# Segment-specific piece sizes for the per-type edge lists, with the first segment's list writes reordered

A Trainium2 kernel in raw Bass, reviewed for correctness before it was run.

## The reference

~~~python
import numpy as np
import jax
import jax.numpy as jnp
def _softmax(x, axis=-1):
    return jax.nn.softmax(x, axis=axis)
def _gelu(x):
    return jax.nn.gelu(x, approximate=True)
def _silu(x):
    return jax.nn.silu(x)
def _sigmoid(x):
    return jax.nn.sigmoid(x)
def _layernorm(x, axis=-1, eps=1e-05):
    m = jnp.mean(x, axis=axis, keepdims=True)
    v = jnp.var(x, axis=axis, keepdims=True)
    return (x - m) / jnp.sqrt(v + eps)
def _scatter_add(tgt, idx, src, axis=0):
    return tgt.at[idx].add(src)
def _segment_sum(src, seg, n):
    return jax.ops.segment_sum(src, seg, n)
kernel_name = 'mk_gnn_preln_d1_gnn_r64_b75b6d'
def setup_inputs(seed: int=0):
    np.random.seed(seed)
    _w = jnp.asarray
    def _rec_inputs():
        import jax
        import jax.numpy as jnp
        _gk = jax.random.key(seed)
        x = -0.000202 + 1 * jax.random.normal(jax.random.fold_in(_gk, 1), (100000, 128), jnp.float32)
        src = jax.random.randint(jax.random.fold_in(_gk, 2), (50000,), 0, 100000, jnp.int32)
        dst = jax.random.randint(jax.random.fold_in(_gk, 3), (50000,), 0, 100000, jnp.int32)
        _o = jnp.argsort(dst, stable=True)
        src = src[_o]
        dst = dst[_o]
        edge_type_4 = jax.random.randint(jax.random.fold_in(_gk, 12), (50000,), 0, 4, jnp.int32)
        return (x, src, dst, edge_type_4)
    x, src, dst, edge_type_4 = _rec_inputs()
    def _L0_gnn_setup():
        import jax, jax.numpy as jnp
        import numpy as np
        N_NODES = 50000
        N_EDGES = 10000
        HIDDEN = 128
        EDGE_TYPES = 4
        key = jax.random.key(seed)
        ks = jax.random.split(key, 12)
        H, T = (HIDDEN, EDGE_TYPES)
        s1 = 1.0 / np.sqrt(2 * H)
        s2 = 1.0 / np.sqrt(H)
        return {'x': jax.random.normal(ks[0], (N_NODES, H), dtype=jnp.float32), 'edge_index': jax.random.randint(ks[1], (2, N_EDGES), 0, N_NODES, dtype=jnp.int64), 'edge_type': jax.random.randint(ks[2], (N_EDGES,), 0, T, dtype=jnp.int64), 'W1': jax.random.uniform(ks[3], (T, 2 * H, H), jnp.float32, -s1, s1), 'b1': jax.random.uniform(ks[4], (T, H), jnp.float32, -s1, s1), 'W2': jax.random.uniform(ks[5], (T, H, H), jnp.float32, -s2, s2), 'b2': jax.random.uniform(ks[6], (T, H), jnp.float32, -s2, s2), 'W_ih': jax.random.uniform(ks[7], (3 * H, H), jnp.float32, -s2, s2), 'W_hh': jax.random.uniform(ks[8], (3 * H, H), jnp.float32, -s2, s2), 'b_ih': jax.random.uniform(ks[9], (3 * H,), jnp.float32, -s2, s2), 'b_hh': jax.random.uniform(ks[10], (3 * H,), jnp.float32, -s2, s2)}
    _L0_gnn_all = _L0_gnn_setup()
    _L0_gnn_in = {k: v for k, v in _L0_gnn_all.items() if k in ('W1', 'b1', 'W2', 'b2', 'W_ih', 'W_hh', 'b_ih', 'b_hh')}
    del _L0_gnn_all
    return {'x': x, 'src': src, 'dst': dst, 'edge_type_4': edge_type_4, 'L0_gnn_W1': _L0_gnn_in['W1'], 'L0_gnn_b1': _L0_gnn_in['b1'], 'L0_gnn_W2': _L0_gnn_in['W2'], 'L0_gnn_b2': _L0_gnn_in['b2'], 'L0_gnn_W_ih': _L0_gnn_in['W_ih'], 'L0_gnn_W_hh': _L0_gnn_in['W_hh'], 'L0_gnn_b_ih': _L0_gnn_in['b_ih'], 'L0_gnn_b_hh': _L0_gnn_in['b_hh']}
def reference(x, src, dst, edge_type_4, L0_gnn_W1, L0_gnn_b1, L0_gnn_W2, L0_gnn_b2, L0_gnn_W_ih, L0_gnn_W_hh, L0_gnn_b_ih, L0_gnn_b_hh):
    import jax
    import jax.numpy as jnp
    def _L0_gnn_ref(x, edge_index, edge_type, W1, b1, W2, b2, W_ih, W_hh, b_ih, b_hh):
        import jax, jax.numpy as jnp
        import numpy as np
        N_NODES = 50000
        N_EDGES = 10000
        HIDDEN = 128
        EDGE_TYPES = 4
        num_nodes = x.shape[0]
        src, dst = (edge_index[0], edge_index[1])
        msg_input = jnp.concatenate([x[src], x[dst]], axis=1)
        n_types = W1.shape[0]
        msgs = jnp.zeros((msg_input.shape[0], x.shape[1]), dtype=x.dtype)
        for t in range(n_types):
            h = jax.nn.relu(msg_input @ W1[t] + b1[t])
            m = h @ W2[t] + b2[t]
            msgs = msgs + jnp.where((edge_type == t)[:, None], m, jnp.zeros((), x.dtype))
        agg = jax.ops.segment_sum(msgs, dst, num_segments=num_nodes)
        gi = agg @ W_ih.T + b_ih
        gh = x @ W_hh.T + b_hh
        i_r, i_z, i_n = jnp.split(gi, 3, axis=1)
        h_r, h_z, h_n = jnp.split(gh, 3, axis=1)
        r = jax.nn.sigmoid(i_r + h_r)
        z = jax.nn.sigmoid(i_z + h_z)
        n = jnp.tanh(i_n + r * h_n)
        return (1.0 - z) * n + z * x
    edge_index = jnp.stack([src, dst])
    h = jnp.maximum(_layernorm(x, axis=-1), 0.0)
    x = x + _L0_gnn_ref(h, edge_index, edge_type_4, L0_gnn_W1, L0_gnn_b1, L0_gnn_W2, L0_gnn_b2, L0_gnn_W_ih, L0_gnn_W_hh, L0_gnn_b_ih, L0_gnn_b_hh)
    return x
_drawn_inputs = setup_inputs
def setup_inputs(seed=0):
    import zlib
    import numpy as np
    out = dict(_drawn_inputs(seed))
    spreads = {}
    factors = {'L0_gnn_b1': 27.024, 'L0_gnn_b2': 6.062, 'L0_gnn_b_hh': 4.909, 'L0_gnn_b_ih': 2.683}
    for name, (base, spread) in spreads.items():
        noise = np.random.default_rng([zlib.crc32(name.encode()), seed]).standard_normal(out[name].shape)
        drawn = base * np.exp(spread * noise) if base else spread * noise
        out[name] = jnp.asarray(drawn.astype(out[name].dtype))
    for name, factor in factors.items():
        out[name] = (out[name] * factor).astype(out[name].dtype)
    return out
~~~

## The kernel before

This version passed the check below.

Parts that the change does not touch are left out, as marked.

~~~python
from contextlib import ExitStack
import concourse.bass as bass
from concourse import mybir
F32 = mybir.dt.float32
F32R = mybir.dt.float32r
I32 = mybir.dt.int32
ALU = mybir.AluOpType
ACT = mybir.ActivationFunctionType
AX_X = mybir.AxisListType.X
P = 128
D = 128
TYPES = 4
TILES = 4
GROUP = TILES * P
HALF = GROUP // 2
WIN = 64
EPS = 1e-5
RSQRT_SEED = 0x5F3759DF
CAP_TILES = 102
CAP = CAP_TILES * P
UNITS = 2 * CAP_TILES
PITCH = 272
ROW = 2 * D + 1
TAG = 2 * D
UNROLL = 8
HEAD = 64
LAG = 20
AHEAD = 7
MARGIN = 5
PIECES = (32, 16, 8)
LONGEST = PIECES[0]
VALUE_BITS = 17
KEY_ONE = 1 << 29
PICK_OPS = 22
SPAN = (1 << 12) - 1
WRITE_FROM = 16
WRITE_EVERY = 4
WRITE_HEAD = 112
LIST_HEAD = 128
LN_COLS = 32
LN_ROOTS = 12
def groups_of(rows):
    return -(-rows // GROUP)
def due(value):
    return not isinstance(value, int) or value > 0
def within(g, count):
    return not isinstance(g, int) or 0 <= g < count
def uses(g, slot, ring, inc):
    return (g - slot) * (inc // ring) + inc
def pipeline(nc, eng, last, loop_end, step, head=HEAD):
    for i in range(0, head):
        step(i, i % UNROLL)
    with nc.Fori(head, loop_end - UNROLL + 1, UNROLL, engines=[eng.engine], hint_back_edge=True) as i:
        for j in range(UNROLL):
            step(i + j, j)
    for i in range(loop_end, last + 1):
        step(i, i % UNROLL)
def gnn_layer(nc, x, edge_rows, dst_cols, dst_flat, types, W1, b1, W2, b2, WihT, WhhT, b_ih, b_hh, out):
    NODES = x.shape[0]
    NG = groups_of(NODES)
    EG = edge_rows.shape[1]
    ECOLS = EG * TILES
    EROWS = ECOLS * P
    SEGMENTS = -(-ECOLS // P)
    BOUNDS = 2 * NG
    BP = BOUNDS // 4
    LAST = NG - 1 + LAG + 2
    LOOP_END = (UNITS - 2) // UNROLL * UNROLL
    JUNK = TYPES * CAP
    WRITES = SEGMENTS * TYPES * 2 * len(PIECES)
    lists = nc.dram_tensor("lists", (JUNK + WRITES * P * LONGEST, 2), I32, kind="Internal").ap()
    DENSE = TYPES * CAP
    MROWS = DENSE + NG * GROUP
    messages = nc.dram_tensor("messages", (MROWS, PITCH), F32, kind="Internal").ap()
    node_sums = nc.dram_tensor("node_sums", (NG * GROUP + P, D), F32, kind="Internal").ap()
    starts_dram = nc.dram_tensor("starts", (P * 16,), I32, kind="Internal").ap()
    ctx = ExitStack()
    with ctx:
        def sb(name, shape, dt=F32):
            return ctx.enter_context(nc.sbuf_tensor(name, shape, dt))
        def sem(name):
            return ctx.enter_context(nc.semaphore(name))
# ... lines 83 to 110 left out
        is_type = sb("is_type", [P, TYPES, ECOLS], F32R)
        list_rows = sb("list_rows", [P, SEGMENTS, len(PIECES), 2, TYPES], I32)
        picks = sb("picks", [P, (SEGMENTS - 1) * TYPES, 2, 2 * LONGEST], I32)
        rows_now = sb("rows_now", [P, UNROLL, 2, 2], I32)
        bound_i = sb("bound_i", [P, 4], I32)
# ... lines 116 to 202 left out
        ROW_COLS = 2 * len(PIECES) * TYPES
# ... lines 204 to 239 left out
        bank = [ctx.enter_context(nc.psum_tensor(f"bank{b}", [P, GROUP], F32)) for b in range(8)]
# ... lines 241 to 301 left out
        l_gated = sem("l_gated")
        l_left = [sem(f"l_left{n}") for n in range(2)]
        l_listed = [[sem(f"l_listed{k}_{pair_}") for pair_ in range(2)] for k in range(SEGMENTS)]
        l_loaded = [sem(f"l_loaded{s}") for s in range(UNROLL)]
        e_gathered = [sem(f"e_gathered{s}") for s in range(UNROLL)]
# ... lines 307 to 347 left out
        N_WEIGHTS = 8
        N_SPLITS = 3
        NODE_TILES = NG * TILES
        LN_LAST = max(UNITS, NG - 1 + LAG - 8)
        LN_END = LN_LAST
        GENERAL_STEP = 16
        CHECK_STEP = 14
        block = ctx.enter_context(nc.Block())
        TAIL = NODES - (NG - 1) * GROUP
        parts = [(k, min(P, TAIL - k * P)) for k in range(TILES) if TAIL > k * P]
        def unit_rows(table, q, pair_):
            two = table[2 * pair_ * CAP:2 * (pair_ + 1) * CAP, :].rearrange("(t c) w -> c t w", t=2)
            return two[bass.ds((q - pair_) * (P // 2), P), :, :]
        def segment_of(q):
            return min(SEGMENTS - 1, -(-(q // 2 + 1 + MARGIN) // (P // TILES)) - 1)
        seg_rows = [min(P, ECOLS - k * P) for k in range(SEGMENTS)]
        @block.sync
        def _(sp):
# ... lines 366 to 375 left out
            sp.wait_ge(s_spread, 1)
            sp.dma_start(lists[0:TYPES * CAP, :].rearrange("(p c) k -> p (c k)", p=P), spread_rows).then_inc(s_padded, 16)
            sp.dma_start(w1[:], W1.rearrange("t (k p) o -> p t k o", p=P)).then_inc(s_weights, 16)
            sp.dma_start(w2[:], W2.rearrange("t p o -> p t o")).then_inc(s_weights, 16)
            sp.dma_start(wih[:], WihT).then_inc(s_weights, 16)
            sp.dma_start(whh[:], WhhT).then_inc(s_weights, 16)
            sp.dma_start(bih[:], b_ih).then_inc(s_weights, 16)
            sp.dma_start(bhh[:], b_hh).then_inc(s_weights, 16)
            sp.dma_start(b1_cols[:], b1.rearrange("t p -> p t"), allow_slow_non_contiguous=True).then_inc(s_weights, 16)
            sp.dma_start(b2_two[:], b2.rearrange("(a t) o -> a (t o)", a=1).to_broadcast([P, TYPES * D])
                         ).then_inc(s_weights, 16)
            def load_rows(q, m):
                s = m % UNROLL
                sp.dma_start(rows_now[:, s], unit_rows(lists, q, m % 2)).then_inc(l_loaded[s], 16)
            def wait_listed(k, pair_):
                sp.wait_ge(l_listed[k][pair_], 2 * len(PIECES) * 16)
            for q in range(2):
                wait_listed(0, q)
                load_rows(q, q)
            for n in range(2):
                sp.dma_start(pairs[:, n, :], dst_flat[n:n + EROWS].rearrange("(p c) -> p c", p=P)
                             ).then_inc(s_pairs, 16)
            def starts_and_general(i):
                if i == 7:
                    sp.wait_ge(s_starts_i, 1)
                    sp.dma_start(starts_dram.rearrange("(p c) -> p c", p=P), starts_i[:]).then_inc(s_starts_out, 16)
                    sp.wait_ge(s_starts_out, 16)
                    for n in range(2):
                        sp.dma_start(starts_two[:, n, :], starts_dram[4 * n:4 * n + 16 * BP]
                                     .rearrange("(p c) -> p c", p=BP)).then_inc(s_starts_two, 16)
                    sp.dma_start(starts[:], starts_dram[0:4 * BOUNDS].rearrange("(a n) -> a n", a=1)
# ... lines 407 to 428 left out
            def step(i, m):
# ... lines 430 to 437 left out
                if isinstance(i, int) and i == LIST_HEAD - 1:
                    for k in range(segment_of(q) + 1, SEGMENTS):
                        for pair_ in range(2):
                            wait_listed(k, pair_)
                if isinstance(i, int):
                    starts_and_general(i)
                g, s = i - LAG + 2, (m - LAG + 2) % 4
                if within(g, NG):
# ... lines 446 to 449 left out
                    if isinstance(g, int):
                        for q in range(0 if g == 0 else min(g + AHEAD, UNITS), min(g + AHEAD + 1, UNITS)):
                            sp.wait_ge(e_stored[q % UNROLL], uses(q, q % UNROLL, UNROLL, 16))
                    else:
                        q, qs = g + AHEAD, (m - LAG + 2 + AHEAD) % UNROLL
                        sp.wait_ge(e_stored[qs], uses(q, qs, UNROLL, 16))
# ... lines 456 to 466 left out
            for s in range(4):
                last = (NG - 1 - s) // 4 * 4 + s
                extra = 16 * (len(parts) - 1) if last == NG - 1 else 0
                sp.wait_ge(n_stored[s], uses(last, s, 4, 16) + extra)
        @block.gpsimd
        def _(pool):
            G = nc.gpsimd
            G.iota(iota_i[:], pattern=[[1, HALF]], base=0, channel_multiplier=0)
            G.iota(part_i[:], pattern=[[0, 1]], base=0, channel_multiplier=1)
            G.iota(spread_rows.rearrange("p (a n k) -> p a n k", a=3, k=2), pattern=[[0, 3], [1, TYPES * CAP // P // 3], [0, 2]],
                   base=0, channel_multiplier=0).then_inc(s_spread, 1)
            G.iota(spare_i[:, 0:SEGMENTS * ROW_COLS], pattern=[[P * LONGEST, SEGMENTS * ROW_COLS]], base=JUNK,
                   channel_multiplier=LONGEST)
            G.iota(list_base_i, pattern=[[CAP, TYPES]], base=0, channel_multiplier=0)
            G.iota(base_i[:], pattern=[[HALF, 2 * NG]], base=0, channel_multiplier=0)
            G.iota(bound_i[:], pattern=[[HALF, 4]], base=0, channel_multiplier=4 * HALF)
            G.iota(limit_i[:], pattern=[[0, 16]], base=(AHEAD + 1) // 2 * P, channel_multiplier=P)
            G.iota(bound_line_i, pattern=[[HALF, 4 * P]], base=0, channel_multiplier=0)
            G.memset(three_halves[:], 1.5)
            G.memset(g_power[:], -0.5).then_inc(s_iota, 1)
            def write_half(h):
                job, side = h // 2, h % 2
                k, t = job // TYPES, job % TYPES
                rows = slice(0, seg_rows[k])
                source = (picks_0[rows, t, side, :] if k == 0 else picks[rows, job - TYPES, side, :])
                for z, size in enumerate(PIECES):
                    at = 2 * (LONGEST - size) if side else 0
                    written = l_listed[k][t // 2] if side else l_left[job % 2]
                    G.indirect_dma_start(lists, bass.IndirectOffsetOnAxis(ap=list_rows[rows, k, z, side, t:t + 1], axis=0),
                                         source[:, at:at + 2 * size], None).then_inc(written, 16)
            def wait_half(h):
                job, side = h // 2, h % 2
                pool.wait_ge(s_pick, PICK_OPS * (job + 1))
                pool.wait_ge(s_rowed, 1 if job < TYPES else SEGMENTS)
                if side:
                    pool.wait_ge(l_left[job % 2], (job // 2 + 1) * len(PIECES) * 16)
            def gather(q, m, ends_):
                s = m % UNROLL
                for end in ends_:
                    for t in range(2):
                        G.indirect_dma_start(e_x[:, s, 2 * end + t, :], None, x,
                                             bass.IndirectOffsetOnAxis(ap=rows_now[:, s, t, end:end + 1], axis=0)
                                             ).then_inc(e_gathered[s], 16)
            def transfers_may_start(turn):
                pool.wait_ge(l_gated, turn)
                G.tensor_tensor(gate_word[:, 0:1], g_power[0:1, 0:1], g_power[0:1, 0:1], ALU.add).then_inc(l_gated, 1)
            def general_sums():
                pool.wait_ge(s_general, 1)
                with pool.If(pool.value_load(general[:], min_val=0, max_val=1) > 0):
                    pool.wait_ge(g_cleared, 16 * (NODE_TILES + 1))
                    G.tensor_tensor(gate_word[:, 1:2], g_power[0:1, 0:1], g_power[0:1, 0:1], ALU.add).then_inc(g_gated, 1)
                    with pool.Fori(0, ECOLS) as c:
                        pool.wait_ge(g_indexed, c + 1)
                        pool.wait_ge(g_gated, 3 * c + 1)
                        G.tensor_tensor(gate_word[:, 1:2], g_power[0:1, 0:1], g_power[0:1, 0:1], ALU.add).then_inc(g_gated, 1)
                        for end in range(2):
# ... lines 523 to 525 left out
                        G.indirect_dma_start(g_sum, None, node_sums,
                                             bass.IndirectOffsetOnAxis(ap=g_idx[:, 2:3], axis=0)).then_inc(g_fetched, 16)
                        pool.wait_ge(g_vared, c + 1)
                        G.tensor_tensor(g_rstd[:], g_var[:], g_power[:], ALU.pow).then_inc(g_rooted, 1)
                        pool.wait_ge(g_summed, c + 1)
                        pool.wait_ge(g_gated, 3 * c + 2)
                        G.tensor_tensor(gate_word[:, 1:2], g_power[0:1, 0:1], g_power[0:1, 0:1], ALU.add).then_inc(g_gated, 1)
                        G.indirect_dma_start(node_sums, bass.IndirectOffsetOnAxis(ap=g_idx[:, 2:3], axis=0),
                                             g_sum, None).then_inc(g_scattered, 16)
                        pool.wait_ge(g_scattered, 16 * c + 16)
                        pool.wait_ge(g_gated, 3 * c + 3)
                        G.tensor_tensor(gate_word[:, 1:2], g_power[0:1, 0:1], g_power[0:1, 0:1], ALU.add).then_inc(g_gated, 1)
            pool.wait_ge(s_iota, 1)
            G.tensor_tensor(gate_word[:, 0:1], g_power[0:1, 0:1], g_power[0:1, 0:1], ALU.add).then_inc(l_gated, 1)
            pool.wait_ge(s_padded, 16)
            for h in range(2 * TYPES):
                wait_half(h)
                transfers_may_start(h + 1)
                write_half(h)
            def relative_tags(g, m):
                s = m % 4
                if not within(g, NG):
                    return
                if isinstance(g, int) and g == 0:
                    pool.wait_ge(s_bases, 1)
                pool.wait_ge(n_windowed[s], uses(g, s, 4, 128))
                if due(g - 1):
                    pool.wait_ge(n_seled, g - 1)
                G.tensor_tensor(n_rel[:, s % 2, :].rearrange("p (h k) -> p h k", h=2),
                                n_win[:, s, :, TAG].bitcast(F32).rearrange("p (h k) -> p h k", h=2),
                                base[:, bass.ds(2 * g, 2)].unsqueeze(2).to_broadcast([P, 2, 2]), ALU.add).then_inc(n_reled, 1)
            def inverse_roots(i, m):
                first = i - 5
                if m % 4 != 1 or not within(first, LN_END):
                    return
                slot = (m - 5) % UNROLL // 4
                made = [0]
                def linked(ins, count=1):
                    made[0] += count
                    ins.then_inc(ln_ops, count)
                    pool.wait_ge(ln_ops, first * (LN_ROOTS // 4) + made[0])
                pool.wait_ge(ln_seeded, first + 4)
                for old, new in ((root, root2), (root2, root), (root, None)):
                    linked(G.tensor_tensor(root_t[:], old[:], old[:], ALU.mult))
                    linked(G.tensor_tensor(root_u[:], root_t[:], half_var[:], ALU.mult))
                    linked(G.tensor_tensor(root_t[:], three_halves[:], root_u[:], ALU.subtract), 1 if new is not None else 2)
                    if new is not None:
                        linked(G.tensor_tensor(new[:], root_t[:], old[:], ALU.mult))
                if due(first - 4):
                    pool.wait_ge(e_normed, first - 4)
                if due(first - LAG + 5):
                    pool.wait_ge(n_normed, first - LAG + 5)
                G.tensor_tensor(rstd[:, slot, :], root_t[:], root[:], ALU.mult).then_inc(ln_rooted, 4)
            def half_of(i):
                if not isinstance(i, int) or i < WRITE_FROM or (i - WRITE_FROM) % WRITE_EVERY:
                    return None
                h = 2 * TYPES + (i - WRITE_FROM) // WRITE_EVERY
                return h if h < 2 * TYPES * SEGMENTS else None
            def step(i, m):
                h = half_of(i)
                if within(i, UNITS):
                    pool.wait_ge(l_loaded[m % UNROLL], uses(i, m % UNROLL, UNROLL, 16))
                    if due(i - 7):
                        pool.wait_ge(e_normed, i - 7)
                if h is not None:
                    wait_half(h)
                if m % 4 == 2:
                    relative_tags(i - LAG + 1, m - LAG + 1)
                transfers_may_start(i + 1 + 2 * TYPES)
                if within(i, UNITS):
                    gather(i, m, (0,))
# ... lines 597 to 603 left out
                if isinstance(i, int) and i == 3:
                    pool.wait_ge(s_rank_i, 1)
                    for b in range(4):
                        for k, table in enumerate((dst_flat[0:EROWS], types[0, :])):
                            G.indirect_dma_start(found[:, k, b, :], None, table.rearrange("(c p) -> c p", p=P),
                                                 bass.IndirectOffsetOnAxis(ap=rank_i[:, b:b + 1], axis=0)
                                                 ).then_inc(s_found, 16)
                if isinstance(i, int) and i == GENERAL_STEP:
                    general_sums()
            pipeline(nc, pool, LAST, LOOP_END, step, WRITE_HEAD)
        @block.vector
        def _(dve):
            V = nc.vector
# ... lines 617 to 621 left out
            def begin():
                V.memset(counted[:], 0.0)
                V.memset(first_f[:], 0.0)
                V.memset(last_f[:], 0.0)
# ... lines 626 to 631 left out
                link(V.tensor_copy(iota[:], iota_i[:]))
                V.tensor_scalar(above_r[:], iota[:, 0:P], part[:], None, ALU.is_gt)
                V.tensor_copy(ones_r[:], ones128[:])
                V.tensor_scalar(value_mask[:], part_i[:], 0.0, float((1 << VALUE_BITS) - 1), ALU.mult, ALU.add)
                V.tensor_scalar(level_mask[:], part_i[:], 0.0, float(SPAN << VALUE_BITS), ALU.mult, ALU.add)
                V.tensor_copy(spare_rows, spare_rows_i)
                V.tensor_copy(list_base, list_base_i)
                link(V.tensor_scalar(ident[:], iota[:, 0:P], part[:], None, ALU.is_equal))
                V.tensor_tensor(turn_mask[:, 1:2], value_mask[:], level_mask[:], ALU.bitwise_or)
            def count_segment(k):
                rows = slice(0, seg_rows[k])
                dve.wait_ge(s_rows[k], 32)
                link(V.tensor_scalar(real[rows, :], ends[rows, k, 1, :], float(NODES), None, ALU.is_lt))
                link(V.scalar_tensor_tensor(out=kind_rows[rows, :], in0=type_rows[rows, k, :], scalar=1.0,
                                            in1=real[rows, :], op0=ALU.add, op1=ALU.mult))
                for t in range(TYPES):
                    ins = V.tensor_scalar(masks[rows, k, t, :], kind_rows[rows, :], float(t + 1), None, ALU.is_equal)
                link(ins)
                V.memset(counted[rows, k, TYPES:], 1.0)
                link(V.tensor_reduce(counted[rows, k, 0:TYPES], masks[rows, k, :, :].bitcast(F32), AX_X, ALU.add))
                V.tensor_copy(counted_r[:, k, :], counted[:, k, :]).then_inc(s_counted, 1)
            def turn_sources():
                dve.wait_ge(s_edges, 16)
                V.tensor_copy(src_f.rearrange("p (g j) -> p g j", j=TILES), edge_cols[:, :, 0:TILES]).then_inc(s_src, 1)
            def key_segment(k):
                rows = slice(0, seg_rows[k])
                V.tensor_copy(first_f[rows, k:k + 1], ends[rows, k, 1, 0:1])
                link(V.tensor_copy(last_f[rows, k:k + 1], ends[rows, k, 1, P - 1:P]))
                V.tensor_scalar(far_end[rows, k:k + 1], first_f[rows, k:k + 1], float(SPAN), None, ALU.add)
                link(V.tensor_scalar(key_top[rows, k:k + 1], first_f[rows, k:k + 1],
                                     float(SPAN + (KEY_ONE >> VALUE_BITS)), float(1 << VALUE_BITS), ALU.add, ALU.mult))
                link(V.tensor_scalar(key_rise[rows, :], ends[rows, k, 1, :], -float(1 << VALUE_BITS), key_top[rows, k:k + 1],
                                     ALU.mult, ALU.add))
                V.tensor_scalar(key_level[rows, :], key_rise[rows, :], float(KEY_ONE),
                                float(KEY_ONE + (SPAN << VALUE_BITS)), ALU.max, ALU.min)
                dve.wait_ge(s_src_turned, SEGMENTS)
                link(V.tensor_copy(ends[rows, k, 0, :], bank[1][rows, k * P:(k + 1) * P]))
                link(V.tensor_tensor(keys[rows, k, 0, :], key_level[rows, :], ends[rows, k, 0, :], ALU.bitwise_or))
                link(V.tensor_tensor(keys[rows, k, 1, :], keys[rows, k, 0, :],
                                     turn_mask[rows, 1:2].to_broadcast([seg_rows[k], P]), ALU.bitwise_xor))
            def row_segment(k):
                rows = slice(0, seg_rows[k])
                n = seg_rows[k]
                dve.wait_ge(s_based, k + 1)
                link(V.scalar_tensor_tensor(out=found_here[rows, :], in0=bank[2][rows, k * TYPES:(k + 1) * TYPES],
                                            scalar=float(max(P * (k * P // TILES - MARGIN), 0)),
                                            in1=counted[rows, k, 0:TYPES], op0=ALU.is_ge, op1=ALU.mult))
                V.tensor_tensor(first_row[rows, :], bank[2][rows, k * TYPES:(k + 1) * TYPES], list_base[rows, :], ALU.add)
                for z, size in enumerate(PIECES):
                    ins = V.tensor_scalar(over[rows, z, :], found_here[rows, :], float(size), None, ALU.is_ge)
                link(ins)
                for z, size in enumerate(PIECES):
                    V.scalar_tensor_tensor(out=chosen[rows, z, :], in0=found_here[rows, :], scalar=float(2 * size),
                                           in1=over[rows, z, :], op0=ALU.is_le if z == 0 else ALU.is_lt, op1=ALU.mult)
                    V.scalar_tensor_tensor(out=target[rows, z, 1, :], in0=found_here[rows, :], scalar=-float(size),
                                           in1=first_row[rows, :], op0=ALU.add, op1=ALU.add)
                link(V.tensor_copy(target[rows, :, 0, :], first_row[rows, :].unsqueeze(1).to_broadcast([n, len(PIECES), TYPES])))
                link(V.tensor_tensor(target[rows], target[rows], spare_rows[rows, k], ALU.subtract))
                link(V.tensor_tensor(target[rows], target[rows],
                                     chosen[rows].unsqueeze(2).to_broadcast([n, len(PIECES), 2, TYPES]), ALU.mult))
                V.tensor_tensor(list_rows[rows, k], target[rows], spare_rows[rows, k], ALU.add).then_inc(s_rowed, 1)
            def pick_job(job):
                k, t = job // TYPES, job % TYPES
                rows = slice(0, seg_rows[k])
                out = (picks_0[rows, t] if k == 0 else picks[rows, job - TYPES]).rearrange("p s (n e) -> p s n e", e=2)
                def after(n):
                    dve.wait_ge(s_pick, PICK_OPS * job + n)
                V.tensor_tensor(pick_in[rows], keys[rows, k].bitcast(F32),
                                masks[rows, k, t, :].bitcast(F32).unsqueeze(1).to_broadcast([seg_rows[k], 2, P]), ALU.mult
                                ).then_inc(s_pick, 1)
                after(1)
                for n in range(LONGEST // 8):
                    cols = slice(8 * n, 8 * n + 8)
                    for side in range(2):
# ... lines 706 to 714 left out
                V.tensor_tensor(forward[rows], tops[rows].bitcast(I32),
                                turn_mask[rows].unsqueeze(2).to_broadcast([seg_rows[k], 2, LONGEST]), ALU.bitwise_xor
                                ).then_inc(s_pick, 1)
                after(16)
                V.tensor_tensor(levels[rows], forward[rows],
                                level_mask[rows].unsqueeze(2).to_broadcast([seg_rows[k], 2, LONGEST]), ALU.bitwise_and
                                ).then_inc(s_pick, 1)
                for side in range(2):
                    turned = forward[rows, side, ::-1] if side else forward[rows, side, :]
                    V.tensor_tensor(out[:, side, :, 0], turned, value_mask[rows].to_broadcast([seg_rows[k], LONGEST]),
                                    ALU.bitwise_and).then_inc(s_pick, 1)
                after(17)
# ... lines 727 to 729 left out
                for side in range(2):
                    turned = heights[rows, side, ::-1] if side else heights[rows, side, :]
                    V.tensor_scalar(out[:, side, :, 1], turned, float(NODES - 1), 0.0, ALU.min, ALU.max).then_inc(s_pick, 1)
            def keep_records():
                dve.wait_ge(s_dst, 16)
# ... lines 735 to 738 left out
            def type_edges():
# ... lines 740 to 748 left out
                for t in range(TYPES):
                    V.tensor_scalar(place, type_cols, float(t), None, ALU.is_equal).then_inc(g_type_rows, 1)
                    dve.wait_ge(g_type_rows, 3 + 2 * t)
                    V.scalar_tensor_tensor(out=is_type[:, t, :], in0=dst_f[:], scalar=float(NODES), in1=place,
                                           op0=ALU.is_lt, op1=ALU.mult).then_inc(g_type_rows, 1)
                    dve.wait_ge(g_type_rows, 4 + 2 * t)
            def prepare_weights():
# ... lines 756 to 768 left out
            def rank_bounds():
                V.tensor_copy(bound[:], bound_i[:])
                link(V.tensor_copy(bound_line, bound_line_i))
                for k in range(SEGMENTS):
                    rows = slice(0, seg_rows[k])
                    ins = V.tensor_scalar(passed[rows, k, :], bound_line[rows, :], last_f[rows, k:k + 1], None, ALU.is_gt)
                ins.then_inc(s_passed, 1)
                dve.wait_ge(s_ranked, 1)
                link(V.tensor_copy(ranked[:], bank[3][:, 0:4 * (TYPES + 1)].rearrange("p (b t) -> p b t", b=4)))
                V.tensor_scalar(rank_i[:], ranked[:, :, TYPES], float(ECOLS - 1), None, ALU.min).then_inc(s_rank_i, 1)
            def list_totals():
                link(V.tensor_copy(listed[:], bank[3][:, 64:64 + SEGMENTS * TYPES].rearrange("p (k t) -> p k t", k=SEGMENTS)))
                for k in range(1, SEGMENTS):
                    link(V.tensor_tensor(listed[:, k, :], listed[:, k, :], listed[:, k - 1, :], ALU.add))
            def find_starts():
                dve.wait_ge(s_found, 16 * 8)
                link(V.tensor_copy(found_f, found))
                link(V.tensor_tensor(smaller, found_f[:, 0], bound[:].unsqueeze(2).to_broadcast([P, 4, P]), ALU.is_lt))
                for t in range(TYPES):
                    link(V.scalar_tensor_tensor(out=mine, in0=found_f[:, 1], scalar=float(t), in1=smaller,
                                                op0=ALU.is_equal, op1=ALU.mult))
                    link(V.tensor_reduce(count[:, :, t:t + 1].rearrange("p b a -> p (b a)"), mine, AX_X, ALU.add))
                    link(V.scalar_tensor_tensor(out=starts_f[:, :, t], in0=ranked[:, :, t], scalar=float(t * CAP),
                                                in1=count[:, :, t], op0=ALU.add, op1=ALU.add))
                V.tensor_copy(starts_i[:], starts_f[:].rearrange("p b t -> p (b t)")).then_inc(s_starts_i, 1)
            def check_inputs():
                dve.wait_ge(s_pairs, 32)
                link(V.tensor_tensor(descends, pairs[:, 0, :], pairs[:, 1, :], ALU.is_gt))
                V.tensor_reduce(odd[:, 0:1], descends, AX_X, ALU.add)
                list_totals()
                counts = counted[:, :, 0:TYPES]
                sizes = sized[:].rearrange("p (k t) -> p k t", k=SEGMENTS)
                for k in range(SEGMENTS - 1):
                    link(V.tensor_scalar(short[:, k, :], listed[:, SEGMENTS - 1, :],
                                         float(P * ((k + 1) * P // TILES - MARGIN)), None, ALU.min))
                link(V.tensor_tensor(short[:], listed[:, 0:SEGMENTS - 1, :], short[:], ALU.is_lt))
                V.tensor_reduce(odd[:, 1:2], short[:].rearrange("p k t -> p (k t)"), AX_X, ALU.add)
                link(V.tensor_scalar(sizes, counts, float(2 * LONGEST), None, ALU.is_gt))
                link(V.tensor_reduce(odd[:, 5:6], sized[:], AX_X, ALU.add))
                link(V.scalar_tensor_tensor(out=sizes, in0=counts, scalar=float(PIECES[-1]), in1=counts,
                                            op0=ALU.is_lt, op1=ALU.mult))
                link(V.tensor_reduce(odd[:, 6:7], sized[:], AX_X, ALU.add))
                link(V.tensor_tensor(far_end[:], last_f[:], first_f[:], ALU.subtract))
                link(V.tensor_scalar(far_end[:], far_end[:], float(SPAN), None, ALU.is_gt))
                link(V.tensor_reduce(odd[:, 7:8], far_end[:], AX_X, ALU.add))
                totals = listed[:, SEGMENTS - 1, :]
                link(V.tensor_scalar(odd_some[:, 0:4], totals, float(WIN), None, ALU.is_lt))
                link(V.tensor_scalar(odd_some[:, 4:8], totals, float(CAP - WIN), None, ALU.is_gt))
                link(V.tensor_reduce(odd[:, 2:3], odd_some[:, 0:8], AX_X, ALU.add))
                dve.wait_ge(s_starts_two, 32)
                link(V.tensor_tensor(odd_some[0:BP, :], starts_two[:, 1, :], starts_two[:, 0, :], ALU.subtract))
                link(V.tensor_scalar(odd_some[0:BP, :], odd_some[0:BP, :], float(WIN), None, ALU.is_gt))
                link(V.tensor_reduce(odd[0:BP, 3:4], odd_some[0:BP, :], AX_X, ALU.add))
                link(V.tensor_scalar(limit[:], limit_i[:], float(CAP), float(-WIN), ALU.min, ALU.add))
                limits = limit[:].rearrange("p (b t) -> p b t", t=TYPES)
                late = odd_some[:].rearrange("p (b t) -> p b t", t=TYPES)
                for t in range(TYPES):
                    ins = V.scalar_tensor_tensor(out=late[0:BP, :, t], in0=limits[0:BP, :, t], scalar=float(t * CAP),
                                                 in1=starts_f[0:BP, :, t], op0=ALU.add, op1=ALU.is_lt)
                link(ins)
                link(V.tensor_reduce(odd[0:BP, 4:5], odd_some[0:BP, :], AX_X, ALU.add))
                V.tensor_reduce(odd_sum[:], odd[:], AX_X, ALU.add).then_inc(s_odd, 1)
                dve.wait_ge(s_odd_summed, 1)
                V.tensor_scalar(general[:], bank[BT[0]][0:1, 0:1], 0.5, None, ALU.is_gt).then_inc(s_general, 1)
            def general_sums():
                dve.wait_ge(s_general, 1)
                with dve.If(dve.value_load(general[:], min_val=0, max_val=1) > 0):
                    type_edges()
                    V.memset(g_zero, 0.0).then_inc(g_blank, 1)
                    with dve.Fori(0, ECOLS) as c:
# ... lines 839 to 871 left out
                        for t in range(1, TYPES):
# ... lines 873 to 876 left out
                            if t < TYPES - 1:
                                ins.then_inc(g_messaged, 1)
                            else:
                                ins.then_inc(g_ops, 1)
                        dve.wait_ge(g_across, c + 1)
# ... lines 882 to 887 left out
                    with dve.Fori(0, NODE_TILES) as n:
# ... lines 889 to 891 left out
                        dve.wait_ge(g_blank, 2 * n + 3)
                        V.tensor_scalar(g_tag[:], g_tag[:], float(P), None, ALU.add).then_inc(g_blank, 1)
                        dve.wait_ge(g_blank, 2 * n + 4)
                        V.tensor_tensor(g_row_out[:, D:2 * D].bitcast(F32R), g_row_in, g_row_out[:, 0:D],
# ... lines 896 to 901 left out
            def tile_pair_stats(slot, col, rows):
                return V.bn_stats(bn[:, slot, col:col + 2, :].rearrange("p k c -> p (k c)"),
                                  rows.rearrange("p t d -> p d t"))
            def edge_stats(q, m):
                s, r = m % UNROLL, m % 4
                dve.wait_ge(e_gathered[s], uses(q, s, UNROLL, 64))
                for k in range(0, 4, 2):
                    last = tile_pair_stats(s // 4, 8 * r + k, e_x[:, s, k:k + 2, :])
                return last
            def node_stats(g, m, batch_m):
                s, r, slot = m % UNROLL, batch_m % 4, batch_m % UNROLL // 4
                tail = isinstance(g, int) and g == NG - 1
                dve.wait_ge(n_loaded[s], uses(g, s, UNROLL, 16) + (16 * (len(parts) - 1) if tail else 0))
                for k in range(0, TILES, 2):
                    last = tile_pair_stats(slot, 8 * r + 4 + k,
                                           n_x[:, s, k * D:(k + 2) * D].rearrange("p (t d) -> p t d", t=2))
                return last
            def ln_part(i, m, place):
                third = m % 4
                first = i - third - 4
                if third == 3 or not within(first, LN_END):
                    return
                slot = (m - third - 4) % UNROLL // 4
                if (third, place) == (0, 5):
                    dve.wait_ge(n_stats, min(i, LN_LAST) if isinstance(i, int) else i)
                    if due(first):
                        dve.wait_ge(ln_rooted, first)
# ... lines 929 to 1040 left out
        def _(act):
            A = nc.scalar
# ... lines 1043 to 1171 left out
        def _(pe):
            T = nc.tensor
# ... lines 1174 to 1324 left out
def kernel(**inputs):
# ... lines 1326 to 1352 left out
    args = [nc.dram_tensor(f"in_{name}", a.shape, mybir.dt.from_np(a.dtype), kind="ExternalInput").ap()
            for name, a in arrays.items()]
    out = nc.dram_tensor("out_0", arrays["x"].shape, F32, kind="ExternalOutput").ap()
# ... lines 1356 to 1359 left out
~~~

## The change

The first segment's lists gate the start of the main pipeline, so the change lowers the number of indirect writes needed before it. Each row and type of segment 0 is now written as two overlapping pieces of 26 or 13 records instead of 32, 16 or 8. `FIRST_HALVES` interleaves left and right halves so that each right half's wait on its left half overlaps another job's writes. The semaphore targets and the checks that select the general path follow the new sizes per segment.

~~~diff
--- before.py
+++ after.py
@@ -27,9 +27,11 @@
 LAG = 20
 AHEAD = 7
 MARGIN = 5
 PIECES = (32, 16, 8)
+FIRST_PIECES = (26, 13)
 LONGEST = PIECES[0]
+FIRST_HALVES = (0, 2, 1, 4, 3, 6, 5, 7)
 VALUE_BITS = 17
 KEY_ONE = 1 << 29
 PICK_OPS = 22
 SPAN = (1 << 12) - 1
@@ -38,8 +40,12 @@
 WRITE_HEAD = 112
 LIST_HEAD = 128
 LN_COLS = 32
 LN_ROOTS = 12
+def pieces_of(k):
+    return FIRST_PIECES if k == 0 else PIECES
+def left_writes(job):
+    return sum(len(pieces_of(n // TYPES)) for n in range(job % 2, job + 1, 2))
 def groups_of(rows):
     return -(-rows // GROUP)
 def due(value):
     return not isinstance(value, int) or value > 0
@@ -387,9 +393,9 @@
             def load_rows(q, m):
                 s = m % UNROLL
                 sp.dma_start(rows_now[:, s], unit_rows(lists, q, m % 2)).then_inc(l_loaded[s], 16)
             def wait_listed(k, pair_):
-                sp.wait_ge(l_listed[k][pair_], 2 * len(PIECES) * 16)
+                sp.wait_ge(l_listed[k][pair_], 2 * len(pieces_of(k)) * 16)
             for q in range(2):
                 wait_listed(0, q)
                 load_rows(q, q)
             for n in range(2):
@@ -488,9 +494,9 @@
                 job, side = h // 2, h % 2
                 k, t = job // TYPES, job % TYPES
                 rows = slice(0, seg_rows[k])
                 source = (picks_0[rows, t, side, :] if k == 0 else picks[rows, job - TYPES, side, :])
-                for z, size in enumerate(PIECES):
+                for z, size in enumerate(pieces_of(k)):
                     at = 2 * (LONGEST - size) if side else 0
                     written = l_listed[k][t // 2] if side else l_left[job % 2]
                     G.indirect_dma_start(lists, bass.IndirectOffsetOnAxis(ap=list_rows[rows, k, z, side, t:t + 1], axis=0),
                                          source[:, at:at + 2 * size], None).then_inc(written, 16)
@@ -498,9 +504,9 @@
                 job, side = h // 2, h % 2
                 pool.wait_ge(s_pick, PICK_OPS * (job + 1))
                 pool.wait_ge(s_rowed, 1 if job < TYPES else SEGMENTS)
                 if side:
-                    pool.wait_ge(l_left[job % 2], (job // 2 + 1) * len(PIECES) * 16)
+                    pool.wait_ge(l_left[job % 2], left_writes(job) * 16)
             def gather(q, m, ends_):
                 s = m % UNROLL
                 for end in ends_:
                     for t in range(2):
@@ -537,11 +543,11 @@
                         G.tensor_tensor(gate_word[:, 1:2], g_power[0:1, 0:1], g_power[0:1, 0:1], ALU.add).then_inc(g_gated, 1)
             pool.wait_ge(s_iota, 1)
             G.tensor_tensor(gate_word[:, 0:1], g_power[0:1, 0:1], g_power[0:1, 0:1], ALU.add).then_inc(l_gated, 1)
             pool.wait_ge(s_padded, 16)
-            for h in range(2 * TYPES):
+            for turn, h in enumerate(FIRST_HALVES):
                 wait_half(h)
-                transfers_may_start(h + 1)
+                transfers_may_start(turn + 1)
                 write_half(h)
             def relative_tags(g, m):
                 s = m % 4
                 if not within(g, NG):
@@ -676,12 +682,12 @@
                 link(V.scalar_tensor_tensor(out=found_here[rows, :], in0=bank[2][rows, k * TYPES:(k + 1) * TYPES],
                                             scalar=float(max(P * (k * P // TILES - MARGIN), 0)),
                                             in1=counted[rows, k, 0:TYPES], op0=ALU.is_ge, op1=ALU.mult))
                 V.tensor_tensor(first_row[rows, :], bank[2][rows, k * TYPES:(k + 1) * TYPES], list_base[rows, :], ALU.add)
-                for z, size in enumerate(PIECES):
+                for z, size in enumerate(pieces_of(k)):
                     ins = V.tensor_scalar(over[rows, z, :], found_here[rows, :], float(size), None, ALU.is_ge)
                 link(ins)
-                for z, size in enumerate(PIECES):
+                for z, size in enumerate(pieces_of(k)):
                     V.scalar_tensor_tensor(out=chosen[rows, z, :], in0=found_here[rows, :], scalar=float(2 * size),
                                            in1=over[rows, z, :], op0=ALU.is_le if z == 0 else ALU.is_lt, op1=ALU.mult)
                     V.scalar_tensor_tensor(out=target[rows, z, 1, :], in0=found_here[rows, :], scalar=-float(size),
                                            in1=first_row[rows, :], op0=ALU.add, op1=ALU.add)
@@ -795,19 +801,21 @@
                 dve.wait_ge(s_pairs, 32)
                 link(V.tensor_tensor(descends, pairs[:, 0, :], pairs[:, 1, :], ALU.is_gt))
                 V.tensor_reduce(odd[:, 0:1], descends, AX_X, ALU.add)
                 list_totals()
-                counts = counted[:, :, 0:TYPES]
                 sizes = sized[:].rearrange("p (k t) -> p k t", k=SEGMENTS)
                 for k in range(SEGMENTS - 1):
                     link(V.tensor_scalar(short[:, k, :], listed[:, SEGMENTS - 1, :],
                                          float(P * ((k + 1) * P // TILES - MARGIN)), None, ALU.min))
                 link(V.tensor_tensor(short[:], listed[:, 0:SEGMENTS - 1, :], short[:], ALU.is_lt))
                 V.tensor_reduce(odd[:, 1:2], short[:].rearrange("p k t -> p (k t)"), AX_X, ALU.add)
-                link(V.tensor_scalar(sizes, counts, float(2 * LONGEST), None, ALU.is_gt))
+                V.tensor_scalar(sizes[:, 0, :], counted[:, 0, 0:TYPES], float(2 * FIRST_PIECES[0]), None, ALU.is_gt)
+                link(V.tensor_scalar(sizes[:, 1:, :], counted[:, 1:, 0:TYPES], float(2 * LONGEST), None, ALU.is_gt))
                 link(V.tensor_reduce(odd[:, 5:6], sized[:], AX_X, ALU.add))
-                link(V.scalar_tensor_tensor(out=sizes, in0=counts, scalar=float(PIECES[-1]), in1=counts,
-                                            op0=ALU.is_lt, op1=ALU.mult))
+                V.scalar_tensor_tensor(out=sizes[:, 0, :], in0=counted[:, 0, 0:TYPES], scalar=float(FIRST_PIECES[-1]),
+                                       in1=counted[:, 0, 0:TYPES], op0=ALU.is_lt, op1=ALU.mult)
+                link(V.scalar_tensor_tensor(out=sizes[:, 1:, :], in0=counted[:, 1:, 0:TYPES], scalar=float(PIECES[-1]),
+                                            in1=counted[:, 1:, 0:TYPES], op0=ALU.is_lt, op1=ALU.mult))
                 link(V.tensor_reduce(odd[:, 6:7], sized[:], AX_X, ALU.add))
                 link(V.tensor_tensor(far_end[:], last_f[:], first_f[:], ALU.subtract))
                 link(V.tensor_scalar(far_end[:], far_end[:], float(SPAN), None, ALU.is_gt))
                 link(V.tensor_reduce(odd[:, 7:8], far_end[:], AX_X, ALU.add))
~~~

## The check

The check is the build for the chip, then a run in the instruction-level simulator with its race detector on. The run must end, and the outputs must be finite and agree with the reference within bounds. The ways it can end:

A. it passes
B. a data race: two accesses to the same memory (SBUF, PSUM or DRAM) that nothing orders, a PSUM bank conflict among them
C. a semaphore race: a wait that different increments can meet, or an increment or clear that is not ordered with a wait and can change what the wait sees
D. deadlock or hang: instructions wait on each other for ever, whether the build finds the cycle, the simulator stops, or the run times out
E. NaN or inf turns up in an output or on the way
F. wrong values: finite, but they differ from the reference by more than the check allows
G. a read of memory that was never written or still holds another tile's data, or an access out of bounds
H. the build refuses the kernel: no space, an operand or instruction that the hardware rules do not allow, or a check of the builder such as low-precision accumulation
I. the chip stops the program with an error

## The review, before the run

**Left-half semaphores.** `FIRST_HALVES` runs job0 left, job1 left, job0 right, job2 left, job1 right, job3 left, job2 right, job3 right.
- `l_left[0]` reaches 32 from job 0. The wait is `left_writes(0) * 16 = 32`, and job 2's left half is issued only after that wait.
- Job 2 then waits for 64. `l_left[1]` behaves the same way for jobs 1 and 3.
- Job 4 waits for (2+2+3)·16 = 112, and job 5 likewise.
- No later increment can satisfy an earlier wait. The Trainium skill, "DMA: Bandwidth & Descriptors", says only the full count shows that the data has landed, and every wait here asks for the full count.

**Listed semaphores.** Only right halves increment `l_listed[0][pair_]`: two types × two pieces × 16 = 64. `2 * len(pieces_of(k)) * 16` gives 64 for k = 0 and 96 for the other segments. Safe.

**Gate.** `transfers_may_start(turn + 1)` takes turns 1 to 8. With the initial increment `l_gated` stands at 9, and step 0 waits for `0 + 1 + 8`. Safe.

**Deadlock.** h = 2 now needs `s_pick >= 44` before h = 1 is issued. The visible pick code does not wait on Pool's list writes, and `picks_0` has a separate slice per type. No cycle found.

**DRAM overlap.** The two halves of one row overlap when the count is below 52, and they are ordered by `l_left`. Different types use different `CAP` ranges. Unchosen pieces go to spare slots spaced `LONGEST` = 32 apart, and 26 fits. Reordering across jobs adds no shared address.

**Slices.** For side 1, `at = 2 * (LONGEST - size)` is 12 or 38, and the slice ends at 64 both times. Correct.

**Coverage.** Counts 26 to 52 take piece 0 and counts 13 to 25 take piece 1. The new `sizes` checks flag anything above 52, and anything nonzero below 13, in segment 0. Counts are near Binomial(128, 1/4), with mean 32 and deviation 4.9. An outlier among 512 is unlikely and would select the general path. In `check_inputs` the unlinked first write is followed by a linked one on the same engine, the pattern already used with `ins`.

**`row_segment(0)`: least trusted.** Both loops now use `pieces_of(k)`, so for k = 0 only z = 0 and 1 are filled. Three things remain for z = 2:
- `over[rows, 2]` is unwritten but never read.
- `chosen[rows, 2, :]` is unwritten.
- `target[rows, 2, 1, :]` is unwritten. The broadcast copy fills `target[rows, :, 0, :]`, which is side 0 only.

The following instructions keep the full width. `link(V.tensor_tensor(target[rows], target[rows], spare_rows[rows, k], ALU.subtract))` reads all three pieces on both sides. The multiply then reads `chosen[rows].unsqueeze(2).to_broadcast([n, len(PIECES), 2, TYPES])`. Segment 0 runs first: Pool's first jobs wait only for `s_rowed` of 1, so no earlier segment can have filled these columns. No visible memset covers them, and the change adds none.

Never-written memory is NaN in the simulator. Four columns on 128 partitions of the subtract would therefore give NaN, and the multiply would spread it to z = 2 on both sides. The final add writes it into integer `list_rows[rows, 0, 2]`.

Those indices are never used, because `write_half` also iterates `pieces_of(0)`. The output would stay correct if the run continued. The run stops if the simulator objects to a non-finite intermediate. The neighbouring code restricts nearly every operation to `seg_rows[k]` and zeroes `counted`, `first_f` and `last_f`, which suggests that unwritten lanes matter here.

The one escape is storage. The definitions of `target` and `chosen` are not shown. If they are views of scratch already written with finite values, the unused columns are harmless and the kernel passes.

**Numerics.** List indices are far below 2^24, so the fp32 arithmetic on them is exact.

A 0.36, B 0.02, C 0.01, D 0.02, E 0.38, F 0.03, G 0.16, H 0.01, I 0.01

Forecast: E

## The result

The version read memory that it had not written, or went out of bounds.

~~~text
RuntimeError: Attempt to read data for sbuf tensor e_msg (id: 64) accessed memory that's partially uninitialized
~~~

## The repair

A later version passed the same check. Against the failing version:

~~~diff
--- before.py
+++ after.py
@@ -685,23 +685,26 @@
                 V.tensor_tensor(first_row[rows, :], bank[2][rows, k * TYPES:(k + 1) * TYPES], list_base[rows, :], ALU.add)
                 for z, size in enumerate(pieces_of(k)):
                     ins = V.tensor_scalar(over[rows, z, :], found_here[rows, :], float(size), None, ALU.is_ge)
                 link(ins)
                 for z, size in enumerate(pieces_of(k)):
                     V.scalar_tensor_tensor(out=chosen[rows, z, :], in0=found_here[rows, :], scalar=float(2 * size),
                                            in1=over[rows, z, :], op0=ALU.is_le if z == 0 else ALU.is_lt, op1=ALU.mult)
                     V.scalar_tensor_tensor(out=target[rows, z, 1, :], in0=found_here[rows, :], scalar=-float(size),
                                            in1=first_row[rows, :], op0=ALU.add, op1=ALU.add)
-                link(V.tensor_copy(target[rows, :, 0, :], first_row[rows, :].unsqueeze(1).to_broadcast([n, len(PIECES), TYPES])))
-                link(V.tensor_tensor(target[rows], target[rows], spare_rows[rows, k], ALU.subtract))
-                link(V.tensor_tensor(target[rows], target[rows],
-                                     chosen[rows].unsqueeze(2).to_broadcast([n, len(PIECES), 2, TYPES]), ALU.mult))
-                V.tensor_tensor(list_rows[rows, k], target[rows], spare_rows[rows, k], ALU.add).then_inc(s_rowed, 1)
+                nz = len(pieces_of(k))
+                link(V.tensor_copy(target[rows, 0:nz, 0, :],
+                                   first_row[rows, :].unsqueeze(1).to_broadcast([n, nz, TYPES])))
+                link(V.tensor_tensor(target[rows, 0:nz], target[rows, 0:nz], spare_rows[rows, k, 0:nz], ALU.subtract))
+                link(V.tensor_tensor(target[rows, 0:nz], target[rows, 0:nz],
+                                     chosen[rows, 0:nz].unsqueeze(2).to_broadcast([n, nz, 2, TYPES]), ALU.mult))
+                V.tensor_tensor(list_rows[rows, k, 0:nz], target[rows, 0:nz], spare_rows[rows, k, 0:nz], ALU.add
+                                ).then_inc(s_rowed, 1)
             def pick_job(job):
                 k, t = job // TYPES, job % TYPES
                 rows = slice(0, seg_rows[k])
                 out = (picks_0[rows, t] if k == 0 else picks[rows, job - TYPES]).rearrange("p s (n e) -> p s n e", e=2)
                 def after(n):
                     dve.wait_ge(s_pick, PICK_OPS * job + n)
                 V.tensor_tensor(pick_in[rows], keys[rows, k].bitcast(F32),
                                 masks[rows, k, t, :].bitcast(F32).unsqueeze(1).to_broadcast([seg_rows[k], 2, P]), ALU.mult
                                 ).then_inc(s_pick, 1)
~~~

## Why

The fault is in `row_segment`. The change shortened the two loops that fill per-piece scratch, but left the whole-tile operations after them at the old width.

For segment 0, `pieces_of(0)` is `(26, 13)`, so `for z, size in enumerate(pieces_of(k))` runs for z = 0 and 1 only. It writes `chosen[rows, z, :]` and `target[rows, z, 1, :]` for those two pieces. The broadcast copy to `target[rows, :, 0, :]` then fills side 0 of all three pieces. `target` holds 3 pieces × 2 sides × 4 types = 24 values per partition, and 20 of them are written. The four at z = 2, side 1 are not. `chosen` holds 12 values, of which 8 are written.

The next line reads all 24: `V.tensor_tensor(target[rows], target[rows], spare_rows[rows, k], ALU.subtract)`. The multiply then reads all 12 of `chosen[rows]`. A read covering both written and unwritten values fits the tool's "partially uninitialized". Before the change, three loop trips wrote every value.

The message names `e_msg`, not `target` or `chosen`. The likely reading is that one or both are views into that buffer, borrowed as scratch before the edge pipeline fills it. Their definitions are left out, so this is an inference. If `target` lies there, the subtract is the first bad read. If only `chosen` does, the multiply is. The message does not settle which.

The repair touches nothing but these lines, and the check then passed, so the fault lies in them. It sets `nz = len(pieces_of(k))` and cuts every operand to `0:nz`.
- The narrowed subtract and multiply remove the reads of values this call never wrote.
- The final add must be narrowed too, because `target[rows]` at full width would still include z = 2, side 1.
- The narrower copy only drops a write that is no longer needed.
- The slices of `spare_rows` follow the new shape.

This cures the fault rather than silencing the check, because the width read now equals the width written for every k. `list_rows[rows, 0, 2]` is no longer written. That is harmless, since `write_half` reads only `enumerate(pieces_of(k))`. For the other segments `nz` is 3 and nothing changes.

`FIRST_HALVES`, `left_writes`, the changed wait counts and the split `sizes` checks are unchanged by the repair, and the repaired version passed, so they did not cause this.

## On a chip

By the code shown, probably only the checker objects: stale SBUF bytes would be computed into `list_rows[rows, 0, 2]`, which `write_half` never uses for segment 0, so the outputs would not depend on them. This rests on the code alone; no chip run is shown.

## The review in hindsight

The review found the cause. It listed `chosen[rows, 2, :]` and `target[rows, 2, 1, :]` as unwritten and quoted the full-width subtract as the reader. It then gave case E 0.38 and case G 0.16.

The step that went wrong is "Four columns on 128 partitions of the subtract would therefore give NaN". It assumed the read would go through and that trouble would begin with the value produced. The run stopped on the read itself. The review's own list of unwritten operands already described a read of never-written memory, and that read comes before any NaN it could produce.

The 0.36 for passing rested, at least in part, on `target` and `chosen` possibly being views of scratch already written. The definitions are left out, so that doubt was fair. The tool's naming of `e_msg` suggests that at least one of them is borrowed scratch, but not fully written there.

Its findings on the semaphores, the order of halves, the gate and the slices fit the outcome, since the repair left all of them alone.

## What to carry to other kernels

When a loop bound becomes dependent on the item, list every operation that takes the whole tile the loop fills, and compare the width it reads with the width now written. Lanes whose results are never used still count: the simulator stopped at the read, although the repaired kernel passes without those values. A broadcast write that fills one side of a dimension can hide that the other side is empty, so count the written elements per axis.
